# A change to a kernel

A Trainium2 kernel in raw Bass. Each change is traced through the code before it is run; then its result is given, and at the end why.

## The inputs

From the reference program:

~~~python
kernel_name = 'mk_seq_preln_d1_jaxref_r8_da3bb0'
~~~

The reference program's inputs, by name, type and shape:

~~~text
L0_attn_x: float32 [8, 512, 128]
L0_attn_Wq: float32 [128, 128]
L0_attn_bq: float32 [128]
L0_attn_Wk: float32 [128, 128]
L0_attn_bk: float32 [128]
L0_attn_Wv: float32 [128, 128]
L0_attn_bv: float32 [128]
L0_attn_Wo: float32 [128, 128]
L0_attn_bo: float32 [128]
L0_ffn_Wg_s: float32 [256, 128]
L0_ffn_Wu_s: float32 [256, 128]
L0_ffn_Wd_s: float32 [128, 256]
L0_ffn_Wg: float32 [8, 256, 128]
L0_ffn_Wu: float32 [8, 256, 128]
L0_ffn_Wd: float32 [8, 128, 256]
L0_ffn_Wr: float32 [8, 128]
L0_ffn_rb: float32 [8]
~~~

## The kernel

This version passes the check below. Parts that the changes do not touch are left out, as marked.

~~~python
from contextlib import ExitStack
import numpy as np
import concourse.bass as bass
from concourse import mybir
ALU = mybir.AluOpType
ACT = mybir.ActivationFunctionType
AX = mybir.AxisListType
F32 = mybir.dt.float32
F16 = mybir.dt.float16
U32 = mybir.dt.uint32
I32 = mybir.dt.int32
P = 128
ROWS, SEQ, DM = 8, 512, 128
HEADS, DK = 16, 8
GROUPS, PER = 4, 4
TT = SEQ // P
EXP, HID, CH = 9, 256, 2
ROUTED = EXP - 1
PAD = ROUTED + 6
# ... lines 20 to 24 left out
SIN_SCALE = -float(np.nextafter(np.float32(2.0 * np.pi / GRID), np.float32(0.0)))
# ... lines 26 to 33 left out
XSCALE, WSCALE = 256.0, 64.0
HSCALE = 16.0
UNSCALE = 1.0 / (XSCALE * WSCALE)
DOWN_UNSCALE = 1.0 / (HSCALE * WSCALE)
# ... lines 38 to 40 left out
SLOTS = 2 * GROUPS * TT
# ... lines 42 to 45 left out
TAIL = ROWS * SLOTS
# ... lines 47 to 51 left out
S_COPYO, S_OUT, S_RES, S_STATS2, S_AGGR2, S_POW2, S_APPLY2, S_XHI, S_XLO = 3, 6, 7, 8, 9, 9, 11, 14, 15
S_XT2, S_COPYX2, S_ROUTE, S_LOGIT, S_TANH, S_TOP, S_CHOOSE = 16, 17, 19, 20, 20, 21, 22
S_PREFIX, S_DISPATCH, S_SCATTER = 23, 24, 27
# ... lines 55 to 98 stand in the diff
            slots.append(a)
        a += 1
    return tiles, slots
TILES, GU_SLOT = plan()
NT = len(TILES)
# ... lines 104 to 109 left out
D_SLOT = down_slots()
HID_SLOT = GU_SLOT
ROUTED_TILES = [i for i, tile in enumerate(TILES) if tile[0] == SPARSE]
RANK = {i: r for r, i in enumerate(ROUTED_TILES)}
D_MAIN = sum(a < TAIL + 2 for a in D_SLOT)
GU_MAIN = sum(a < TAIL + 2 for a in GU_SLOT)
LAST_TILE = {}
for _i, _tile in enumerate(TILES):
    LAST_TILE[_tile[:2]] = _i
END = D_SLOT[-1] + 1
# ... lines 120 to 132 stand in the diff
Y_SLOT = [D_SLOT[i] + 1 for i in ROUTED_TILES]
LAST_RANK = [RANK[LAST_TILE[SPARSE, g]] for g in range(len(ROUTE_GROUPS))]
def gather_slots():
    taken = {scatter_slot(g, k) for g in range(len(ROUTE_GROUPS)) for k in range(SCATTERS[g])}
    out = []
    for g in range(len(ROUTE_GROUPS)):
        a, mine = Y_SLOT[LAST_RANK[g]] + 6, []
        while len(mine) < SCATTERS[g]:
            if a not in taken:
                mine.append(a)
                taken.add(a)
            a += 1
        out.append(mine)
    return out
GATHER_SLOT = gather_slots()
GATHERS_BEFORE = [sum(SCATTERS[:g]) for g in range(len(ROUTE_GROUPS))]
def combine_slot(g, row):
# ... lines 150 to 156 stand in the diff
LO_DVE = [i for i in HI_ACT if HID_SLOT[i] + 1 in _gathering or GATHER_SLOT[-1][-1] <= HID_SLOT[i] <= GATHER_SLOT[-1][-1] + 3]
HI_DVE = [i for i in range(NT) if i not in HI_ACT]
LO_POOL = [i for i in range(NT) if i not in LO_DVE]
LO_SLOT = [a + 1 if i in HI_ACT else a for i, a in enumerate(HID_SLOT)]
Y_ACT = [i for i in ROUTED_TILES if D_SLOT[i] >= TAIL + 2]
READ_DVE = [i for i in range(NT) if i not in Y_ACT]
def at(slots):
    found = {}
    for i, a in enumerate(slots):
        found.setdefault(a, []).append(i)
# ... lines 167 to 173 stand in the diff
def scatters_at(a):
    return [(g, k // (2 * TT), k // 2 % TT, k % 2) for g in range(len(ROUTE_GROUPS))
            for k in [a - scatter_slot(g, 0)] if 0 <= k < SCATTERS[g]]
def gathers_at(a):
    return [(g, k // (2 * TT), k // 2 % TT, k % 2) for g in range(len(ROUTE_GROUPS))
            for k, slot in enumerate(GATHER_SLOT[g]) if slot == a]
# ... lines 180 to 186 left out
def sine_attention_moe_kernel(nc, x, wq, bq, wk, bk, wv, bv, wo, bo, wgu, wd, wr, rb, ident, out):
    with ExitStack() as ctx:
        def sb(name, shape, dt=F32):
            return ctx.enter_context(nc.sbuf_tensor(name, shape, dt))
        def ps(name, shape):
            return ctx.enter_context(nc.psum_tensor(name, shape, F32))
        def sem(name):
            return ctx.enter_context(nc.semaphore(name))
        def sems(name, n):
            return [sem(f"{name}{i}") for i in range(n)]
        def dram(name, shape, dt):
            return nc.dram_tensor(name, shape, dt, kind="Internal").ap()
# ... lines 199 to 222 left out
        q_parts, k_parts, k_minus = (sb(n, [P, 2, SEQ], F16) for n in ("q_parts", "k_parts", "k_minus"))
        o_t = sb("o_t", [P, SEQ])
        x_pack = [sb(f"x_pack{i}", [P, TT, 2 * DM], F16) for i in range(4)]
        x2_t = [sb(f"x2_t{i}", [P, 2 * SEQ], F16) for i in range(TURNED)]
        first_q, first_k = (x2_t[i][:, :].rearrange("p (h t) -> p h t", h=2) for i in range(2))
        put_q_hi, put_q_lo, put_k_hi, put_k_lo = (
# ... lines 229 to 235 stand in the diff
        hid_lo = [sb(f"hid_lo{i}", [P, HID], F16) for i in range(HB)]
        y_sb = [sb(f"y_sb{i}", [P, DM]) for i in range(YR)]
        y_back = sb("y_back", [P, MAXN * 2 + SCATTERS[-1], DM])
        stage = [y_back[:, :, :].rearrange("p t n -> p (t n)")[:, i * WCOLS:(i + 1) * WCOLS] for i in range(2)]
        zeros = sb("zeros", [P, 2 * DM], F16)
        logit, tanh_z = sb("logit", [P, TT, ROUTED]), sb("tanh_z", [P, TT, ROUTED])
        prob, rest = sb("prob", [P, TT, PAD]), sb("rest", [P, TT, PAD])
        top8, wanted = sb("top8", [P, TT, 8]), sb("wanted", [P, TT, 8])
        mask = [sb(f"mask{i}", [P, MAXN + 1, ROUTED], F16) for i in range(2)]
        weight = [sb(f"weight{i}", [P, MAXN, ROUTED]) for i in range(2)]
        place = [[sb(f"place{i}{c}", [P, MAXN], U32) for c in "ab"] for i in range(len(ROUTE_GROUPS))]
        share = [[sb(f"share{i}{c}", [P, MAXN]) for c in "ab"] for i in range(len(ROUTE_GROUPS))]
        expert = [sb(f"expert{i}", [P, MAXT], I32) for i in range(len(ROUTE_GROUPS))]
        spread, whole = sb("spread", [P, ROUTED]), sb("whole", [P, ROUTED])
        scan = [sb(f"scan{i}", [P, 2 * ROUTED]) for i in range(4)]
        before = sb("before", [P, ROUTED])
        pos, chosen = sb("pos", [P, MAXN, ROUTED]), sb("chosen", [P, MAXN, ROUTED])
        far, both = sb("far", [P, MAXN]), sb("both", [P, MAXN])
        is_far, far_w, near_w = (sb(n, [P, MAXN, ROUTED]) for n in ("is_far", "far_w", "near_w"))
        tile_no, started, passed = sb("tile_no", [P, MAXT]), sb("started", [P, MAXT, ROUTED]), sb("passed", [P, MAXT])
# ... lines 256 to 263 stand in the diff
        magic_step, magic_rows, bias_ready = sem("magic_step"), sem("magic_rows"), sem("bias_ready")
        staged, w_hi_ready, w_split = sems("staged", 2), sem("w_hi_ready"), sem("w_split")
        stats_done, mv_done, var_ready, rstd_ready = (
            sems(n, 2) for n in ("stats_done", "mv_done", "var_ready", "rstd_ready"))
        xn_ready, xs_ready, x_hi_ready, pack_ready = (sem(n) for n in ("xn_ready", "xs_ready", "x_hi_ready", "pack_ready"))
        res_ready = sem("res_ready")
        xt1_done, xt_ready = sem("xt1_done"), sem("xt_ready")
        q_done, k_done, v_done = sem("q_done"), sem("k_done"), sem("v_done")
        qf_ready, kf_ready, v_ready = sem("qf_ready"), sem("kf_ready"), sem("v_ready")
        q_hi_ready, k_hi_ready = sem("q_hi_ready"), sem("k_hi_ready")
        q_split, k_split, k_negated = sem("q_split"), sem("k_split"), sem("k_negated")
        q_stored, k_stored = sem("q_stored"), sem("k_stored")
        puts_clear, puts_ready, put_done = sem("puts_clear"), sem("puts_ready"), sem("put_done")
        q_placed, k_placed, q_loaded, k_loaded = sem("q_placed"), sem("k_placed"), sem("q_loaded"), sem("k_loaded")
        scored, sined, summed = sem("scored"), sem("sined"), sem("summed")
        o_ready, y_done, x1_done = sem("o_ready"), sem("y_done"), sem("x1_done")
        xt2_done, x2t_ready = sem("xt2_done"), sem("x2t_ready")
        r_done, logit_ready, tanh_ready = sem("r_done"), sem("logit_ready"), sem("tanh_ready")
        top_step, mask_ready, weight_ready = sem("top_step"), sem("mask_ready"), sem("weight_ready")
        ranked, pos_ready, place_step, places_ready, experts_ready, shares_ready = (
            sem(n) for n in ("ranked", "pos_ready", "place_step", "places_ready", "experts_ready", "shares_ready"))
        cleared, scattered, gathered = sem("cleared"), sem("scattered"), sems("gathered", 3)
        xt_loaded, y_stored = sems("xt_loaded", XT), sems("y_stored", YR)
# ... lines 287 to 292 stand in the diff
            return x_all[:, (b * TT + t) * DM:(b * TT + t + 1) * DM]
        block = ctx.enter_context(nc.Block())
        def gu_bank(i):
            return g_banks[i % BANKS] if i >= GU_MAIN else g_ps[:, :]
        def d_bank(i):
            return (d_banks[i % BANKS] if i >= D_MAIN else d_ps[:, :])[:, 0:DM]
        def own(e):
            return ROUTED if e == 0 else e - 1
        def wait_hi(engine, i):
            if i in HI_ACT:
                engine.wait_ge(hi_by_act, HI_ACT.index(i) + 1)
            else:
                engine.wait_ge(hi_by_dve, HI_DVE.index(i) + 1)
        def wait_lo(engine, i):
            if i in LO_DVE:
                engine.wait_ge(lo_by_dve, LO_DVE.index(i) + 1)
            else:
                engine.wait_ge(lo_by_pool, LO_POOL.index(i) + 1)
        def wait_read(engine, i):
            if i in Y_ACT:
                engine.wait_ge(y_copied, Y_ACT.index(i) + 1)
            else:
                engine.wait_ge(d_read, READ_DVE.index(i) + 1)
        def back_rows(g, row):
            return 2 * MAXN if g == len(ROUTE_GROUPS) - 1 else row * 2 * TT
        def gathers_of(g, row):
            return gathered[2 if g == len(ROUTE_GROUPS) - 1 else row]
        def scattered_by(g):
            return 16 * (GATHERS_BEFORE[g] + SCATTERS[g])
        @block.sync
        def _(sync):
            x_tiles = x.rearrange("b (t p) d -> p b t d", p=P)
            out_rows = out.rearrange("b (t p) d -> p b t d", p=P)
# ... lines 326 to 334 left out
            def store_q(n):
                sync.wait_ge(q_split, n + 1)
                hi, lo = (q_parts[:, i:i + 1, :] for i in range(2))
                sync.dma_start(q_four[:, 0:2], hi.broadcast_to([P, 2, SEQ])).then_inc(q_stored, 16)
                sync.dma_start(q_four[:, 2:4], lo.broadcast_to([P, 2, SEQ])).then_inc(q_stored, 16)
                sync.dma_start(q_three[:, 0:2], hi.broadcast_to([P, 2, SEQ])).then_inc(q_stored, 16)
                sync.dma_start(q_three[:, 2:3], lo).then_inc(q_stored, 16)
# ... lines 342 to 355 left out
            def stage_weights(e):
                if e >= 2:
                    sync.wait_ge(w_split, e - 1)
                mine = stage[e % 2]
# ... lines 360 to 389 stand in the diff
            sync.dma_start(bo_s[:, :], bo.partition_broadcast(P)).then_inc(ld_small, 16)
            sync.dma_start(rb_s[:, :], rb.partition_broadcast(P)).then_inc(ld_small, 16)
# ... lines 392 to 394 left out
            for a in range(END + 1):
                b, s = divmod(a, SLOTS)
                ahead = s - FIRST_SHIFT if b == 0 else s
                for r in ROWS_AT.get(a, ()):
                    load_rows(r)
                for r in Y_AT.get(a, ()):
                    store_y(r)
                if s == 2 and b + 2 < ROWS:
# ... lines 403 to 409 stand in the diff
                        store_q(b + 1)
                    if ahead == S_LOADQ:
# ... lines 412 to 416 left out
                e = prep_at(a - 2)
                if e is not None and e + 2 < EXP:
# ... lines 419 to 428 stand in the diff
                sync.wait_ge(y_stored[i], 16 * len(range(i, len(ROUTED_TILES), YR)))
        @block.tensor
        def _(pe):
# ... lines 432 to 445 left out
            def project_k(n, bank):
                if n:
                    pe.wait_ge(qf_ready, n + 1)
                if n >= 2:
                    pe.wait_ge(x1_done, n - 1)
# ... lines 451 to 458 left out
            def scores(b, u):
# ... lines 460 to 466 left out
                if b or u >= 2:
                    pe.wait_ge(sined, b * SLOTS + u - 1)
# ... lines 469 to 510 left out
            def route(j):
                pe.wait_ge(x2t_ready, j + 1)
                x_t = x2_t[j % TURNED]
                for t in range(TT):
                    here = r_ps[:, t * ROUTED:(t + 1) * ROUTED]
                    hi, lo = (x_t[:, half * SEQ + t * P:half * SEQ + (t + 1) * P] for half in range(2))
# ... lines 517 to 521 left out
            def ranks(g):
                last = ROUTE_GROUPS[g][-1]
                t0 = token_tile(g, ROUTE_GROUPS[g][0], 0)
                picked = mask[g % 2]
                pe.wait_ge(mask_ready, last + 1)
                pe.wait_ge(logit_ready, last + 1)
                pe.matmul(r_ps[:, t0 * ROUTED:(MAXN + 1) * ROUTED], upper[:, :],
                          picked[:, t0:MAXN + 1, :].rearrange("p t e -> p (t e)"), start=True, stop=False, skip_group_check=True)
                for t in range(t0, MAXN):
                    later = MAXN - t
                    mm = pe.matmul(r_ps[:, (t + 1) * ROUTED:(MAXN + 1) * ROUTED].rearrange("p (t e) -> p t e", e=ROUTED), ones[:, :],
                                   picked[:, t:t + 1, :].broadcast_to([P, later, ROUTED]),
                                   start=False, stop=(later == 1), skip_group_check=True)
                mm.then_inc(ranked, 1)
            place_of = {}
            def look_up(g, first, end):
                pe.wait_ge(experts_ready, g + 1)
                _, found = nc.values_load_multi_w_load_instructions(
                    expert[g][0:1, first:end], engines=[mybir.EngineType.PE], min_val=0, max_val=(ROUTED - 1) * P,
                    skip_runtime_bounds_check_because="tile_experts clamps the table")
# ... lines 542 to 557 stand in the diff
                pe.wait_ge(w_split, 1 if kind == SHARED else EXP)
                if i >= GU_MAIN + BANKS - 1:
                    pe.wait_ge(hid_ready, i - BANKS + 1)
                elif i:
                    pe.wait_ge(hid_ready, min(i, GU_MAIN))
                bank = gu_bank(i)
                for c in range(2 * CH):
                    here = bank[:, c * P:(c + 1) * P]
# ... lines 566 to 569 left out
                mm.then_inc(gu_done, 1)
            def down(i):
# ... lines 572 to 576 left out
                here = d_bank(i)
                for c in range(CH):
                    hi, lo = (half[i % HB][:, c * P:(c + 1) * P] for half in (hid_hi, hid_lo))
# ... lines 580 to 607 left out
            for a in range(END + 1):
                b, s = divmod(a, SLOTS)
                tail = a - TAIL
# ... lines 611 to 640 left out
                if 1 <= b < ROWS:
                    if s == S_OUT:
                        project_out(b - 1)
                    if s == S_XT2:
# ... lines 645 to 651 stand in the diff
                if tail == E_XT2:
# ... lines 653 to 658 stand in the diff
                act.wait_ge(xt1_done, n + 1)
                if n:
                    act.wait_ge(v_done, n)
                act.activation(xn_t[:, :], r_ps[:, :], ACT.Copy).then_inc(xt_ready, 1)
            def scale_q(n, bank):
# ... lines 664 to 666 left out
                act.activation(qf[:, :], bank, ACT.Identity, bias=bqs[:, 0:1], scale=float(QSCALE)).then_inc(qf_ready, 1)
            def scale_k(n, bank):
# ... lines 669 to 671 left out
                act.activation(kf[:, :], bank, ACT.Identity, bias=bks[:, 0:1], scale=KSCALE).then_inc(kf_ready, 1)
            def sine(b, u):
                k = u // 2
                act.wait_ge(scored, b * SLOTS + u + 1)
                if b or k >= RING:
                    act.wait_ge(summed, b * UNITS + k - RING + 1)
                act.activation(attn[k % RING][:, 2 * (u % 2):2 * (u % 2) + 2, :], score[u % 2][:, :, :], ACT.Sin,
                               scale=SIN_SCALE).then_inc(sined, 1)
# ... lines 680 to 684 left out
            def copy_x2(j):
                act.wait_ge(xt2_done, j + 1)
                act.activation(x2_t[j % TURNED][:, :], r_ps[:, :].bitcast(F16), ACT.Copy).then_inc(x2t_ready, 1)
            def tanh_half(j):
                act.wait_ge(logit_ready, j + 1)
                act.activation(tanh_z[:, :, :], logit[:, :, :], ACT.Tanh, scale=0.5).then_inc(tanh_ready, 1)
            def silu(i):
                act.wait_ge(gu_done, i + 1)
                if i >= 2:
                    act.wait_ge(hid_ready, i - 1)
                act.activation(gate[i % 2][:, :], gu_bank(i)[:, 0:HID], ACT.Silu, scale=UNSCALE).then_inc(gate_ready, 1)
            def hidden_hi(i):
                act.wait_ge(hid_ready, i + 1)
                act.wait_ge(down_done, i - HB + 1)
                act.activation(hid_hi[i % HB][:, :], hid[i % HR][:, :], ACT.Copy).then_inc(hi_by_act, 1)
            def copy_y(i):
                r = RANK[i]
                act.wait_ge(down_done, i + 1)
                if r >= YR:
                    act.wait_ge(y_stored[r % YR], 16 * (r // YR))
# ... lines 705 to 721 left out
            for a in range(END + 1):
                b, s = divmod(a, SLOTS)
                tail = a - TAIL
# ... lines 725 to 756 left out
        def _(dve):
# ... lines 758 to 812 left out
            def k_neg(n):
                dve.wait_ge(k_split, n + 1)
                dve.tensor_scalar(k_minus[:, :, :], k_parts[:, :, :], -1.0, None, ALU.mult).then_inc(k_negated, 1)
# ... lines 816 to 820 left out
            def place_keys(pair, bank):
                dve.wait_ge(put_done, 1 + pair if pair < 2 else 2 * pair + 1)
                dve.tensor_scalar(keys[0][:, pair, :], bank, k_rest[:, 0:1], None, ALU.add).then_inc(k_placed, 1)
            def place_queries(pair, bank):
                dve.wait_ge(put_done, 2 * pair + 2)
                dve.tensor_scalar(queries[0][:, pair, :], bank, q_rest[:, 0:1], None, ALU.add).then_inc(q_placed, 1)
# ... lines 827 to 837 left out
            def residual(j):
                dve.wait_ge(y_done, j + 1)
                dve.wait_ge(res_ready, j + 1)
                dve.tensor_tensor(x_row(j), r_ps[:, :], x_row(j), ALU.add).then_inc(x1_done, 1)
                dve.wait_ge(x1_done, j + 1)
            def pack_hi(j):
                dve.wait_ge(xs_ready, 2 * j + 2)
                if j == 0:
                    dve.wait_ge(consts, 3)
                if j >= 4:
                    dve.wait_ge(scattered, scattered_by(GROUP_OF[j - 4]))
                    dve.wait_ge(xt2_done, j - 3)
                dve.tensor_copy(x_pack[j % 4][:, :, 0:DM], xs[:, :, :]).then_inc(x_hi_ready, 1)
            def pack_lo(j):
                dve.wait_ge(x_hi_ready, j + 1)
                mine = x_pack[j % 4]
                dve.tensor_tensor(mine[:, :, DM:2 * DM], xs[:, :, :], mine[:, :, 0:DM], ALU.subtract).then_inc(pack_ready, 1)
            def logits(j):
                dve.wait_ge(r_done, j + 1)
                bias = rb_s[:, :].unsqueeze(1).broadcast_to([P, TT, ROUTED])
                dve.scalar_tensor_tensor(out=logit[:, :, :], in0=r_ps[:, 0:TT * ROUTED].rearrange("p (t e) -> p t e", t=TT),
                                         scalar=UNSCALE, in1=bias, op0=ALU.mult, op1=ALU.add).then_inc(logit_ready, 1)
            def top_two(j):
                step = 4 * j
                dve.wait_ge(tanh_ready, j + 1)
                dve.tensor_scalar(prob[:, :, 0:ROUTED], tanh_z[:, :, :], 0.5 * DOWN_UNSCALE, 0.5 * DOWN_UNSCALE, ALU.mult, ALU.add).then_inc(top_step, 1)
                dve.wait_ge(top_step, step + 1)
                for t in range(TT):
                    ins = dve.max(top8[:, t, :], prob[:, t, 0:ROUTED])
                ins.then_inc(top_step, 1)
# ... lines 868 to 883 stand in the diff
                dve.wait_ge(place_step, 13 * g + k)
            def parts(g):
                t0 = token_tile(g, ROUTE_GROUPS[g][0], 0)
                tiles, n = slice(t0, MAXN), MAXN - t0
                dve.wait_ge(ranked, g + 1)
                dve.tensor_scalar(spread[:, :], r_ps[:, MAXN * ROUTED:(MAXN + 1) * ROUTED], 63.5, 1.0 / P, ALU.add, ALU.mult).then_inc(place_step, 1)
                settle(g, 1)
                dve.tensor_scalar(whole[:, :], spread[:, :], TO_WHOLE, None, ALU.add).then_inc(place_step, 1)
                settle(g, 2)
                dve.tensor_scalar(scan[0][:, ROUTED:], whole[:, :], TO_WHOLE, None, ALU.subtract).then_inc(place_step, 1)
                settle(g, 3)
                for k in range(3):
                    dve.tensor_tensor(scan[k + 1][:, ROUTED:], scan[k][:, ROUTED:], scan[k][:, ROUTED - (1 << k):2 * ROUTED - (1 << k)], ALU.add).then_inc(place_step, 1)
                    settle(g, 4 + k)
                dve.tensor_tensor(before[:, :], scan[3][:, ROUTED:], scan[0][:, ROUTED:], ALU.subtract).then_inc(place_step, 1)
                settle(g, 7)
                dve.scalar_tensor_tensor(out=pos[:, tiles, :], in0=before[:, :].unsqueeze(1).broadcast_to([P, n, ROUTED]), scalar=float(P),
                                         in1=r_ps[:, t0 * ROUTED:MAXN * ROUTED].rearrange("p (t e) -> p t e", e=ROUTED),
                                         op0=ALU.mult, op1=ALU.add).then_inc(pos_ready, 1)
            def places(g):
                tiles = slice(token_tile(g, ROUTE_GROUPS[g][0], 0), MAXN)
                dve.wait_ge(pos_ready, g + 1)
                dve.scalar_tensor_tensor(out=chosen[:, tiles, :], in0=pos[:, tiles, :], scalar=1.0, in1=mask[g % 2][:, tiles, :],
                                         op0=ALU.add, op1=ALU.mult).then_inc(place_step, 1)
                settle(g, 8)
                dve.tensor_reduce(far[:, tiles], chosen[:, tiles, :], AX.X, ALU.max)
                dve.tensor_reduce(both[:, tiles], chosen[:, tiles, :], AX.X, ALU.add).then_inc(place_step, 1)
                settle(g, 9)
                dve.scalar_tensor_tensor(out=place[g][0][:, tiles], in0=both[:, tiles], scalar=-1.0, in1=far[:, tiles],
                                         op0=ALU.add, op1=ALU.subtract)
                dve.tensor_scalar(place[g][1][:, tiles], far[:, tiles], -1.0, None, ALU.add).then_inc(places_ready, 1)
            def tile_experts(g):
                nt = GTILES[g]
                ends = scan[3][0:1, ROUTED:].unsqueeze(1).broadcast_to([1, nt, ROUTED])
                dve.tensor_tensor(started[0:1, 0:nt, :], ends, tile_no[0:1, 0:nt].unsqueeze(2).broadcast_to([1, nt, ROUTED]), ALU.is_le).then_inc(place_step, 1)
                settle(g, 10)
                dve.tensor_reduce(passed[0:1, 0:nt], started[0:1, 0:nt, :], AX.X, ALU.add).then_inc(place_step, 1)
                settle(g, 11)
                dve.tensor_scalar(expert[g][0:1, 0:nt], passed[0:1, 0:nt], float(ROUTED - 1), float(P), ALU.min, ALU.mult).then_inc(experts_ready, 1)
            def shares(g):
                t0 = token_tile(g, ROUTE_GROUPS[g][0], 0)
                tiles, n = slice(t0, MAXN), MAXN - t0
                w = weight[g % 2][:, tiles, :]
                dve.tensor_tensor(is_far[:, tiles, :], chosen[:, tiles, :], far[:, tiles].unsqueeze(2).broadcast_to([P, n, ROUTED]), ALU.is_equal).then_inc(place_step, 1)
                settle(g, 12)
                dve.tensor_tensor(far_w[:, tiles, :], is_far[:, tiles, :], w, ALU.mult).then_inc(place_step, 1)
                settle(g, 13)
                dve.tensor_tensor(near_w[:, tiles, :], w, far_w[:, tiles, :], ALU.subtract).then_inc(shares_ready, 1)
                dve.tensor_reduce(share[g][1][:, tiles], far_w[:, tiles, :], AX.X, ALU.add)
                dve.wait_ge(shares_ready, 2 * g + 1)
                dve.tensor_reduce(share[g][0][:, tiles], near_w[:, tiles, :], AX.X, ALU.add).then_inc(shares_ready, 1)
            def hidden(i):
                dve.wait_ge(gate_ready, i + 1)
                if i >= HR:
                    wait_lo(dve, i - HR)
                dve.scalar_tensor_tensor(out=hid[i % HR][:, :], in0=gu_bank(i)[:, HID:2 * HID], scalar=UNSCALE * HSCALE, in1=gate[i % 2][:, :],
                                         op0=ALU.mult, op1=ALU.mult).then_inc(hid_ready, 1)
# ... lines 941 to 943 left out
                if i >= HB:
                    dve.wait_ge(down_done, i - HB + 1)
                dve.tensor_copy(hid_hi[i % HB][:, :], hid[i % HR][:, :]).then_inc(hi_by_dve, 1)
            def hidden_lo(i):
# ... lines 948 to 954 stand in the diff
                    r = RANK[i]
                    if r >= YR:
# ... lines 957 to 970 stand in the diff
                    dve.wait_ge(gathers_of(g, row), 16 * 2 * TT * (1 if g == len(ROUTE_GROUPS) - 1 else g + 1))
                    wait_read(dve, LAST_TILE[SHARED, j])
# ... lines 973 to 975 left out
                for t in range(TT):
                    tile = token_tile(g, j, t)
# ... lines 978 to 987 left out
            dve.tensor_tensor(magic_back[:, :], id_s[:, BACK_ROW:BACK_ROW + 1], id_s[:, 64 + BACK_ROW:64 + BACK_ROW + 1], ALU.add).then_inc(magic_step, 1)
# ... lines 989 to 991 left out
            dve.tensor_scalar(two_back[:, :], magic_back[:, :], TWO_BACK_K, None, ALU.mult).then_inc(magic_step, 1)
# ... lines 993 to 997 left out
            dve.scalar_tensor_tensor(out=magic[:, :], in0=magic_sum[:, :], scalar=TWO_MAGIC_K, in1=two_back[:, :],
                                     op0=ALU.mult, op1=ALU.subtract).then_inc(magic_step, 1)
# ... lines 1000 to 1018 left out
            for a in range(END + 1):
                b, s = divmod(a, SLOTS)
                tail = a - TAIL
# ... lines 1022 to 1057 left out
                if b + 2 < ROWS:
# ... lines 1059 to 1061 left out
                    if s == S_AGGR1:
                        norm_aggr(b + 2, 0)
                    if s in (S_APPLY1, S_APPLY1 + 1):
# ... lines 1065 to 1071 stand in the diff
                        norm_stats(j, 1)
                    if s == S_AGGR2:
                        norm_aggr(j, 1)
# ... lines 1075 to 1100 left out
                if tail == E_XHI:
                    pack_hi(ROWS - 1)
                if tail == E_XLO:
                    pack_lo(ROWS - 1)
                if tail == E_LOGIT:
                    logits(ROWS - 1)
                if tail == E_TOP:
# ... lines 1108 to 1113 stand in the diff
                for g, row in combines_at(a):
                    combine(g, row, 0)
# ... lines 1116 to 1118 left out
        def _(pool):
# ... lines 1120 to 1122 left out
            def add_bo(n):
                pool.wait_ge(xn_ready, 2 * n + 2)
                row = x_row(n).rearrange("p (t d) -> p t d", t=TT)
                pool.tensor_tensor(row, row, bo_s[:, :].unsqueeze(1).broadcast_to([P, TT, DM]), ALU.add).then_inc(res_ready, 1)
            def weights_hi(e):
                pool.wait_ge(staged[e % 2], 32 * (e // 2 + 1))
                for k in range(PIECES):
                    ins = pool.tensor_scalar(w_hi[k][:, own(e), :], stage[e % 2][:, k * P:(k + 1) * P], WSCALE, 1.0, ALU.mult, ALU.mult)
                ins.then_inc(w_hi_ready, 1)
            def hidden_lo(i):
                wait_hi(pool, i)
                pool.tensor_tensor(hid_lo[i % HB][:, :], hid[i % HR][:, :], hid_hi[i % HB][:, :], ALU.subtract).then_inc(lo_by_pool, 1)
            def scatter(g, row, t, c):
                j = ROUTE_GROUPS[g][row]
# ... lines 1137 to 1144 stand in the diff
                tile = token_tile(g, j, t)
                if (row, t, c) == (0, 0, 0):
                    for i in range(YR):
# ... lines 1148 to 1154 stand in the diff
            pool.memset(vals[1][:, :, :], 0.0).then_inc(consts, 1)
            pool.wait_ge(consts, 1)
# ... lines 1157 to 1172 left out
            pool.tensor_scalar(id16[:, :], id_s[:, :], 1.0, 1.0, ALU.mult, ALU.mult).then_inc(consts, 1)
            pool.wait_ge(ld_r, 16)
            pool.tensor_scalar(wr64[:, :], wr_s[:, :], WSCALE, 1.0, ALU.mult, ALU.mult).then_inc(table_step, 1)
            pool.wait_ge(table_step, 1)
            pool.tensor_scalar(wr_hi[:, :], wr64[:, :], 1.0, 1.0, ALU.mult, ALU.mult).then_inc(table_step, 1)
# ... lines 1178 to 1227 left out
~~~

## The check

Each version is built for the chip and then run in the instruction-level simulator with its race detector on. The run must end, and the outputs must be finite and agree with the reference within bounds. A version can fail by a data race, a semaphore race, a deadlock, NaN or inf, wrong values, a read of memory that it has not written, or a refusal by the build. The simulator fills memory that was never written with NaN and refuses most reads of bytes that still belong to an earlier tile. The race detector takes semaphore waits and drains, with what follows from them, as order. Queue order serves between TensorE's matmuls and transposes, except in the row-tile case below; on another engine it does not order a compute instruction's write after an earlier compute instruction's read, whatever the distance. It also counts as data races, when nothing orders them, two engines on one PSUM bank and 32-partition quadrant, reads included; two matmuls from different row tiles of one tiling mode into one bank and quadrant; and two Pool instructions in which different Q7 cores both read or both write the same 16 partitions, the cores being counted from each operand's start partition. A wait on an engine's compute instruction covers its earlier compute instructions. Most reads of SBUF or PSUM bytes last written under another tensor's name are refused, padding included.

## Change 1, to the kernel above

~~~diff
--- before.py
+++ after.py
@@ -55,44 +55,39 @@
 E_COPYO, E_OUT, E_RES, E_POW2, E_APPLY2, E_XHI, E_XLO = 1, 3, 3, 4, 5, 7, 8
 E_XT2, E_COPYX2, E_ROUTE, E_LOGIT, E_TANH, E_TOP, E_CHOOSE = 10, 10, 12, 12, 12, 13, 14
 E_TILES = 13
+E_PREFIX, E_DISPATCH, E_SCATTER = 15, 16, 18
 PLACE_AT = {1: 2, 3: 3, 9: 4, 11: 5, 17: 6, 19: 7}
 FIRST_SHIFT = 2
 PREP_FIRST, PREP_EVERY = 12, 4
-ROUTE_GROUPS = [(0, 1), (2, 3), (4, 5), (6,)]
-DENSE = 7
+ROUTE_GROUPS = [(0, 1), (2, 3), (4, 5), (6,), (7,)]
 GROUP_OF = {j: g for g, rows in enumerate(ROUTE_GROUPS) for j in rows}
 GTILES = [2 * TT * len(rows) + ROUTED - 1 for rows in ROUTE_GROUPS]
 MAXT = max(GTILES)
 MAXN = TT * max(len(rows) for rows in ROUTE_GROUPS)
-XT, HR, HB, YR = 5, 5, 8, 6
+XT, HR, HB, YR = 3, 5, 8, 6
 BATCH = 6
 BANKS = 3
 def token_tile(g, j, t):
     return MAXN - TT * len(ROUTE_GROUPS[g]) + TT * ROUTE_GROUPS[g].index(j) + t
 def scatter_slot(g, k):
-    return SLOTS * (ROUTE_GROUPS[g][-1] + 1) + S_SCATTER + k
+    last = ROUTE_GROUPS[g][-1]
+    return TAIL + E_SCATTER + k if last == ROWS - 1 else SLOTS * (last + 1) + S_SCATTER + k
 SCATTERS = [2 * TT * len(rows) for rows in ROUTE_GROUPS]
-SHARED, SPARSE, FULL = "shared", "sparse", "full"
+SHARED, SPARSE = "shared", "sparse"
 def plan():
-    shared = [(SLOTS * (j + 1) + S_COPYX2 + 3, (SHARED, j, t, None)) for j in range(ROWS - 1) for t in range(TT)]
-    sparse = [(scatter_slot(g, SCATTERS[g]) + 8, (SPARSE, g, i, None)) for g in range(len(ROUTE_GROUPS)) for i in range(GTILES[g])]
+    shared = [(TAIL + E_TILES if j == ROWS - 1 else SLOTS * (j + 1) + S_COPYX2 + 3, (SHARED, j, t)) for j in range(ROWS) for t in range(TT)]
+    sparse = [(scatter_slot(g, SCATTERS[g]) + 8, (SPARSE, g, i)) for g in range(len(ROUTE_GROUPS)) for i in range(GTILES[g])]
     tiles, slots = [], []
     for a in range(SLOTS + 1, TAIL, 2):
         queue = sparse if sparse and sparse[0][0] <= a else shared
         if queue and queue[0][0] <= a:
             tiles.append(queue.pop(0)[1])
             slots.append(a)
-    late = [tile for _, tile in shared]
-    dense = [(SHARED, DENSE, t, None) for t in range(TT)] + [(FULL, DENSE, t, e) for t in range(TT) for e in range(ROUTED)]
     a = TAIL
-    while sparse or late or dense:
+    while sparse or shared:
         ready = sparse and sparse[0][0] <= a
-        other = not ready or (a - TAIL) % 3 == 0
-        if late and other:
-            tiles.append(late.pop(0))
-            slots.append(a)
-        elif a >= TAIL + E_TILES and dense and other:
-            tiles.append(dense.pop(0))
+        if shared and shared[0][0] <= a and (not ready or (a - TAIL) % 8 == 0):
+            tiles.append(shared.pop(0)[1])
             slots.append(a)
         elif ready:
             tiles.append(sparse.pop(0)[1])
@@ -120,13 +115,16 @@
 def batches():
     return [(g, a, min(a + BATCH, GTILES[g])) for g in range(len(ROUTE_GROUPS)) for a in range(0, GTILES[g], BATCH)]
 BATCHES = batches()
+LOADS = [range(RANK[TILES.index((SPARSE, g, k))], RANK[TILES.index((SPARSE, g, min(k + 1, GTILES[g] - 1)))] + 1)
+         for g in range(len(ROUTE_GROUPS)) for k in range(0, GTILES[g], 2)]
+LOAD_OF = {r: n for n, ranks in enumerate(LOADS) for r in ranks}
 def row_slots():
     out = []
-    for r, i in enumerate(ROUTED_TILES):
-        g = TILES[i][1]
+    for n, ranks in enumerate(LOADS):
+        g = TILES[ROUTED_TILES[ranks[0]]][1]
         a = scatter_slot(g, SCATTERS[g]) + 1
-        if r >= XT:
-            a = max(a, GU_SLOT[ROUTED_TILES[r - XT]] + 1)
+        if n >= XT:
+            a = max(a, GU_SLOT[ROUTED_TILES[LOADS[n - XT][-1]]] + 1)
         out.append(max(a, out[-1]) if out else a)
     return out
 ROW_SLOT = row_slots()
@@ -150,7 +148,7 @@
     last = GATHER_SLOT[g][2 * TT * (row + 1) - 1]
     if g == len(ROUTE_GROUPS) - 1:
         return last + 6
-    return max(last + 8, TAIL + 16) if last + 8 >= TAIL else last + 8
+    return max(last + 8, TAIL + 24) if last + 8 >= TAIL else last + 8
 END = max(END, combine_slot(len(ROUTE_GROUPS) - 1, 0) + 3)
 HI_ACT = [i for i, a in enumerate(HID_SLOT) if a >= TAIL + 2]
 _gathering = {a for slots in GATHER_SLOT for a in slots}
@@ -167,7 +165,7 @@
     return found
 GU_AT, D_AT, HID_AT, LO_AT = at(GU_SLOT), at(D_SLOT), at(HID_SLOT), at(LO_SLOT)
 ROWS_AT, Y_AT = at(ROW_SLOT), at(Y_SLOT)
-BATCH_AT = at([GU_SLOT[TILES.index((SPARSE, g, first, None))] - 1 for g, first, _ in BATCHES])
+BATCH_AT = at([GU_SLOT[TILES.index((SPARSE, g, first))] - 1 for g, first, _ in BATCHES])
 TURNED = 6
 for _j in range(ROWS - TURNED):
     assert GU_SLOT[LAST_TILE[SHARED, _j]] < SLOTS * (_j + TURNED + 1) + S_XT2
@@ -229,7 +227,7 @@
             x_pack[i][:, :, :].rearrange("p t n -> p (t n)").rearrange("p (j m) -> p j m", j=PAIRS) for i in range(4))
         q_rest, k_rest = sb("q_rest", [P, 1]), sb("k_rest", [P, 1])
         w_hi, w_lo = ([sb(f"{n}{k}", [P, EXP, P], F16) for k in range(PIECES)] for n in ("w_hi", "w_lo"))
-        xt = [sb(f"xt{i}", [P, 2, P], F16) for i in range(XT)]
+        xt = [sb(f"xt{i}", [P, 2, 2 * P], F16) for i in range(XT)]
         gate = [sb(f"gate{i}", [P, HID]) for i in range(2)]
         hid = [sb(f"hid{i}", [P, HID]) for i in range(HR)]
         hid_hi = [sb(f"hid_hi{i}", [P, HID], F16) for i in range(HB)]
@@ -256,8 +254,8 @@
         lane = sb("lane", [P, P])
         q_three, k_three = (dram(n, (P, 3, SEQ), F16) for n in ("q_three", "k_three"))
         q_four, k_four = (dram(n, (P, 4, SEQ), F16) for n in ("q_four", "k_four"))
-        x_sorted = [dram(f"x_sorted{i}", (MAXT * P, 2 * DM), F16) for i in range(2)]
-        y_sorted = [dram(f"y_sorted{i}", (MAXT * P, DM), F32) for i in range(2)]
+        x_sorted = [dram(f"x_sorted{i}", (MAXT * P, 2 * DM), F16) for i in range(3)]
+        y_sorted = [dram(f"y_sorted{i}", (MAXT * P, DM), F32) for i in range(3)]
         ld_x0, ld_x1, ld_x, ld_id, ld_qk, ld_wv, ld_small, ld_wo, ld_r = (
             sem(n) for n in ("ld_x0", "ld_x1", "ld_x", "ld_id", "ld_qk", "ld_wv", "ld_small", "ld_wo", "ld_r"))
         zeroed, lanes, consts, table_step = sem("zeroed"), sem("lanes"), sem("consts"), sem("table_step")
@@ -287,6 +285,8 @@
         gu_done, gate_ready, hid_ready, hi_by_dve, hi_by_act, lo_by_pool, lo_by_dve, down_done, d_read, y_copied = (
             sem(n) for n in ("gu_done", "gate_ready", "hid_ready", "hi_by_dve", "hi_by_act", "lo_by_pool", "lo_by_dve", "down_done", "d_read", "y_copied"))
         half_summed, combined, out_stored = sem("half_summed"), sem("combined"), sem("out_stored")
+        def sorted_at(g):
+            return 2 if g == len(ROUTE_GROUPS) - 1 else g % 2
         def x_row(b):
             return x_all[:, b * TT * DM:(b + 1) * TT * DM]
         def x_tile(b, t):
@@ -360,30 +360,29 @@
                 sync.dma_start(mine[:, 0:2 * HID], wgu[e]).then_inc(staged[e % 2], 16)
                 sync.dma_start(mine[:, 2 * HID:].rearrange("p (c n) -> p c n", c=CH),
                                wd[e].rearrange("(c p) n -> p c n", p=P)).then_inc(staged[e % 2], 16)
-            def load_rows(r):
-                _, g, tile, _ = TILES[ROUTED_TILES[r]]
+            def load_rows(n):
+                ranks = LOADS[n]
+                _, g, tile = TILES[ROUTED_TILES[ranks[0]]]
                 sync.wait_ge(scattered, scattered_by(g))
-                if r >= XT:
-                    sync.wait_ge(gu_done, ROUTED_TILES[r - XT] + 1)
-                sync.dma_start_transpose(xt[r % XT][:, :, :], x_sorted[g % 2][tile * P:(tile + 1) * P, :]).then_inc(xt_loaded[r % XT], 16)
+                if n >= XT:
+                    sync.wait_ge(gu_done, ROUTED_TILES[LOADS[n - XT][-1]] + 1)
+                sync.dma_start_transpose(xt[n % XT][:, :, 0:len(ranks) * P],
+                                         x_sorted[sorted_at(g)][tile * P:(tile + len(ranks)) * P, :]).then_inc(xt_loaded[n % XT], 16)
             def clear(i):
                 sync.wait_ge(zeroed, 1)
                 sync.dma_start(x_sorted[i].rearrange("(t p) n -> p t n", p=P),
                                zeros[:, :].unsqueeze(1).broadcast_to([P, MAXT, 2 * DM])).then_inc(cleared, 16)
             def store_y(r):
                 i = ROUTED_TILES[r]
-                _, g, tile, _ = TILES[i]
-                if tile == 0 and g >= 2:
+                _, g, tile = TILES[i]
+                if tile == 0 and 2 <= g < len(ROUTE_GROUPS) - 1:
                     for row in range(len(ROUTE_GROUPS[g - 2])):
                         sync.wait_ge(gathered[row], 16 * 2 * TT * (g - 1))
                 wait_read(sync, i)
-                sync.dma_start(y_sorted[g % 2][tile * P:(tile + 1) * P, :], y_sb[r % YR][:, :]).then_inc(y_stored[r % YR], 16)
+                sync.dma_start(y_sorted[sorted_at(g)][tile * P:(tile + 1) * P, :], y_sb[r % YR][:, :]).then_inc(y_stored[r % YR], 16)
             def store_row(j, count):
                 sync.wait_ge(combined, count)
                 sync.dma_start(out_rows[:, j], x_row(j).rearrange("p (t d) -> p t d", t=TT)).then_inc(out_stored, 16)
-            def store_last(t):
-                wait_read(sync, TILES.index((FULL, DENSE, t, ROUTED - 1)))
-                sync.dma_start(out_rows[:, DENSE, t], x_tile(DENSE, t)).then_inc(out_stored, 16)
             load_x(0, ld_x0)
             sync.dma_start(wv_s[:, :], wv).then_inc(ld_wv, 16)
             sync.dma_start(bv_s[:, :], bv.partition_broadcast(P)).then_inc(ld_small, 16)
@@ -403,7 +402,7 @@
                     load_x(b + 2, ld_x)
                 if a in (PREP_FIRST - 6, PREP_FIRST - 4):
                     stage_weights((a - PREP_FIRST + 6) // 2)
-                if a in (SLOTS + 16, SLOTS + 18):
+                if a in (SLOTS + 16, SLOTS + 18, SLOTS + 20):
                     clear((a - SLOTS - 16) // 2)
                 if b + 1 < ROWS:
                     if ahead == S_STOREQ:
@@ -419,10 +418,7 @@
                     stage_weights(e + 2)
                 for g, row in combines_at(a - 2):
                     store_row(ROUTE_GROUPS[g][row], combined_rows(g, row))
-                for t in range(TT):
-                    if D_SLOT[TILES.index((FULL, DENSE, t, ROUTED - 1))] == a:
-                        store_last(t)
-            sync.wait_ge(out_stored, 16 * (ROWS - 1 + TT))
+            sync.wait_ge(out_stored, 16 * ROWS)
             sync.wait_ge(q_stored, 64 * (ROWS - 1))
             sync.wait_ge(k_stored, 64 * (ROWS - 1))
             for i in range(YR):
@@ -542,16 +538,17 @@
                 for k, value in enumerate(found):
                     place_of[g, first + k] = value
             def piece(i, part):
-                kind, row, t, e = TILES[i]
+                kind, row, t = TILES[i]
                 if kind == SPARSE:
                     return part[:, :, :].rearrange("p e n -> p (e n)")[:, bass.ds(place_of[row, t], P)]
-                return part[:, own(e + 1 if kind == FULL else 0), :]
+                return part[:, own(0), :]
             def gate_up(i):
-                kind, row, t, e = TILES[i]
+                kind, row, t = TILES[i]
                 if kind == SPARSE:
-                    r = RANK[i]
-                    pe.wait_ge(xt_loaded[r % XT], 16 * (r // XT + 1))
-                    hi, lo = xt[r % XT][:, 0, :], xt[r % XT][:, 1, :]
+                    n = LOAD_OF[RANK[i]]
+                    first = (RANK[i] - LOADS[n][0]) * P
+                    pe.wait_ge(xt_loaded[n % XT], 16 * (n // XT + 1))
+                    hi, lo = (xt[n % XT][:, half, first:first + P] for half in range(2))
                 else:
                     pe.wait_ge(x2t_ready, row + 1)
                     hi, lo = (x2_t[row % TURNED][:, half * SEQ + t * P:half * SEQ + (t + 1) * P] for half in range(2))
@@ -645,7 +642,7 @@
                         xt2(b - 1)
                     if s == S_ROUTE:
                         route(b - 1)
-                    if s == S_PREFIX and b - 1 in GROUP_OF and ROUTE_GROUPS[GROUP_OF[b - 1]][-1] == b - 1:
+                    if s == S_PREFIX and ROUTE_GROUPS[GROUP_OF[b - 1]][-1] == b - 1:
                         ranks(GROUP_OF[b - 1])
                 if tail == E_OUT:
                     project_out(ROWS - 1)
@@ -653,6 +650,8 @@
                     xt2(ROWS - 1)
                 if tail == E_ROUTE:
                     route(ROWS - 1)
+                if tail == E_PREFIX:
+                    ranks(len(ROUTE_GROUPS) - 1)
         @block.scalar
         def _(act):
             def copy_xt(n):
@@ -868,16 +867,15 @@
                 dve.wait_ge(top_step, step + 2)
                 dve.tensor_copy(wanted[:, :, 0:2], top8[:, :, 0:2]).then_inc(top_step, 1)
             def choose(j):
-                g = GROUP_OF.get(j, len(ROUTE_GROUPS))
-                t0 = token_tile(g, j, 0) if j in GROUP_OF else 0
+                g = GROUP_OF[j]
+                t0 = token_tile(g, j, 0)
                 step = 4 * j
                 dve.wait_ge(top_step, step + 3)
                 for t in range(TT):
                     ins = dve.match_replace(rest[:, t, :], wanted[:, t, :], prob[:, t, :], -2.0)
                 ins.then_inc(top_step, 1)
                 dve.wait_ge(top_step, step + 4)
-                if j in GROUP_OF:
-                    dve.tensor_scalar(mask[g % 2][:, t0:t0 + TT, :], rest[:, :, 0:ROUTED], -1.5, None, ALU.is_lt).then_inc(mask_ready, 1)
+                dve.tensor_scalar(mask[g % 2][:, t0:t0 + TT, :], rest[:, :, 0:ROUTED], -1.5, None, ALU.is_lt).then_inc(mask_ready, 1)
                 dve.scalar_tensor_tensor(out=weight[g % 2][:, t0:t0 + TT, :], in0=rest[:, :, 0:ROUTED], scalar=-1.5,
                                          in1=prob[:, :, 0:ROUTED], op0=ALU.is_lt, op1=ALU.mult).then_inc(weight_ready, 1)
             def settle(g, k):
@@ -948,7 +946,7 @@
                 wait_hi(dve, i)
                 dve.tensor_tensor(hid_lo[i % HB][:, :], hid[i % HR][:, :], hid_hi[i % HB][:, :], ALU.subtract).then_inc(lo_by_dve, 1)
             def read_down(i):
-                kind, row, t, e = TILES[i]
+                kind, row, t = TILES[i]
                 dve.wait_ge(down_done, i + 1)
                 here = d_bank(i)
                 if kind == SPARSE:
@@ -957,14 +955,8 @@
                         dve.wait_ge(y_stored[r % YR], 16 * (r // YR))
                     dve.tensor_copy(y_sb[r % YR][:, :], here).then_inc(d_read, 1)
                     return
-                if kind == FULL:
-                    dve.wait_ge(weight_ready, ROWS)
-                    wait_read(dve, TILES.index((FULL, row, t, e - 1) if e else (SHARED, row, t, None)))
-                    scale = weight[len(ROUTE_GROUPS) % 2][:, t, e:e + 1]
-                else:
-                    dve.wait_ge(x1_done, row + 1)
-                    scale = DOWN_UNSCALE
-                dve.scalar_tensor_tensor(out=x_tile(row, t), in0=here, scalar=scale, in1=x_tile(row, t), op0=ALU.mult, op1=ALU.add).then_inc(d_read, 1)
+                dve.wait_ge(x1_done, row + 1)
+                dve.scalar_tensor_tensor(out=x_tile(row, t), in0=here, scalar=DOWN_UNSCALE, in1=x_tile(row, t), op0=ALU.mult, op1=ALU.add).then_inc(d_read, 1)
             def combine(g, row, c):
                 j = ROUTE_GROUPS[g][row]
                 if c == 0:
@@ -1065,7 +1057,7 @@
                         norm_first(b + 2, (0, 1) if s == S_APPLY1 else (2, 3))
                 if 1 <= b < ROWS:
                     j = b - 1
-                    last = j in GROUP_OF and ROUTE_GROUPS[GROUP_OF[j]][-1] == j
+                    last = ROUTE_GROUPS[GROUP_OF[j]][-1] == j
                     if s == S_RES:
                         residual(j)
                     if s == S_STATS2:
@@ -1108,6 +1100,14 @@
                     top_two(ROWS - 1)
                 if tail == E_CHOOSE:
                     choose(ROWS - 1)
+                if tail == E_DISPATCH:
+                    parts(len(ROUTE_GROUPS) - 1)
+                if tail == E_DISPATCH + 1:
+                    places(len(ROUTE_GROUPS) - 1)
+                if tail == E_DISPATCH + 2:
+                    tile_experts(len(ROUTE_GROUPS) - 1)
+                if tail == E_DISPATCH + 7:
+                    shares(len(ROUTE_GROUPS) - 1)
                 e = prep_at(a - 1)
                 if e is not None:
                     split_weights(e)
@@ -1137,8 +1137,8 @@
                 tile = token_tile(g, j, t)
                 if (row, t, c) == (0, 0, 0):
                     pool.wait_ge(places_ready, g + 1)
-                    pool.wait_ge(cleared, 32)
-                pool.indirect_dma_start(out=x_sorted[g % 2], out_offset=bass.IndirectOffsetOnAxis(ap=place[g][c][:, tile:tile + 1], axis=0),
+                    pool.wait_ge(cleared, 48)
+                pool.indirect_dma_start(out=x_sorted[sorted_at(g)], out_offset=bass.IndirectOffsetOnAxis(ap=place[g][c][:, tile:tile + 1], axis=0),
                                         in_=x_pack[j % 4][:, t, :], in_offset=None).then_inc(scattered, 16)
             def gather(g, row, t, c):
                 j = ROUTE_GROUPS[g][row]
@@ -1148,7 +1148,7 @@
                         pool.wait_ge(y_stored[i], 16 * len(range(i, LAST_RANK[g] + 1, YR)))
                     if 0 < g < len(ROUTE_GROUPS) - 1:
                         pool.wait_ge(combined, combined_rows(g - 1, len(ROUTE_GROUPS[g - 1]) - 1))
-                pool.indirect_dma_start(out=y_back[:, back_rows(g, row) + 2 * t + c, :], out_offset=None, in_=y_sorted[g % 2],
+                pool.indirect_dma_start(out=y_back[:, back_rows(g, row) + 2 * t + c, :], out_offset=None, in_=y_sorted[sorted_at(g)],
                                         in_offset=bass.IndirectOffsetOnAxis(ap=place[g][c][:, tile:tile + 1], axis=0)).then_inc(gathers_of(g, row), 16)
             pool.memset(minus_half[:, :], -0.5)
             pool.memset(vals[0][:, :, :], 0.0)
~~~

### Trace

**Step 1. Hunks in order.**
- Constants: tail slots `E_PREFIX, E_DISPATCH, E_SCATTER = 15, 16, 18`; row 7 becomes routed group 4; the FULL (dense) tiles go; `XT` 5 to 3; `scatter_slot` and `plan` change.
- `LOADS`/`LOAD_OF`, `row_slots`: transposing loads take two tiles each.
- `combine_slot` floor moves from TAIL+16 to TAIL+24.
- `xt` is `[P, 2, 2*P]`; `x_sorted`, `y_sorted` get a third buffer, selected by `sorted_at`.
- Sync: `load_rows`, `store_y`, a third `clear`, `store_last` removed, final `out_stored` count.
- PE: `piece`, `gate_up`, and `ranks(4)` in the tail on `r_ps`.
- DVE: `choose` always writes a mask, `read_down` loses FULL, group 4 gets `parts`/`places`/`tile_experts`/`shares`.
- Pool: `cleared` 48, `sorted_at` in scatter and gather.

**Step 2. Schedule by hand.** SLOTS = 2*4*4 = 32, TAIL = 256, MAXN = 8, GTILES = 23, 23, 23, 15, 15. Sparse tiles become ready at 115, 179, 243, 258 (251+8-1+8) and 290 (274+8+8). Before TAIL: g0 takes 115..159, g1 179..223, g2 243..255 (7 tiles). Shared rows 0 to 5 fit in the gaps. Tail: shared at 256, 264, 272, 280, 288, 296, 304; g2 ends at 274, g3 runs 275..291, g4 292..308, and the last shared tile goes at 309. The row 7 shared tiles start at 288, past TAIL+13. Every tile is placed and the loop ends.

**Step 3. Paired loads.** For 23 tiles, k = 22 gives `range(R22, R22+1)`, one tile; otherwise two consecutive ranks, since sparse is a FIFO. Source rows reach `(tile+len)*P` <= 23*128, in bounds. The destination is `[128, 2, len*128]` and the source `[len*128, 256]`: element counts match, dtype is F16, rows are a multiple of 16, and starts are 32-byte aligned, which meets the constraints the Trainium skill states under "DMA Transpose (X-bar)". The one-tile case writes a strided half of `xt`; whether the builder refuses it is not visible.

**Step 4. Can an xt buffer be overwritten early?** Load 3 waits `gu_done >= ROUTED_TILES[LOADS[0][-1]] + 1`, covering both tiles of load 0. PE waits `xt_loaded[n % XT], 16 * (n // XT + 1)`: load 0 waits 16, load 3 waits 32. Load 3 is issued only after the matmuls that waited for 16, so increments do not mix. PE takes `first` = 0 or 128. The load slot is not before GU of the last tile of load n-3 plus one, and it lies before load n's first tile. No cycle arises.

**Step 5. x_sorted.** Scatter(2) and scatter(3) reuse buffers 0 and 1. The last g1 gate_up is at 223, and PE `ranks(3)` at 247 precedes `places_ready` 4; the loads of g1 are therefore complete through `xt_loaded` before scatter(3). Group 4 uses buffer 2, cleared at slot 52 by `clear(2)`: (52-48)//2 = 2. Three clears give 48, and Pool waits 48.

**Step 6. y_sorted.** `store_y` for g = 2, 3 waits `gathered[row] >= 16*8*(g-1)`, that is 128 and 256. Group 1 has two rows, so `gathered[1]` reaches 256. Group 4 has buffer 2 alone. Only 15 of its 23 tiles get written; are unwritten rows gathered? 1024 pairs split over 8 experts need at most 15 tiles, and the gather names rows by `place`, so only written rows are named.

**Step 7. Gathered counts and y_back.** Group 3 now uses `gathered[0]` and rows 0..7; `combine(3,0)` waits 16*8*4 = 512, supplied by groups 0..3. Its gather waits `combined` for the last row of group 2, since 0 < 3 < 4. Group 4 uses `gathered[2]`, wait 128, and rows 16..23 of 24. The weight stage takes 1536 columns, rows 0..11 only, so rows 16..23 have no second user.

**Step 8. Could gather(3) deadlock Pool?** `down_slots` is left out; with a few slots of delay, g2's 16 gathers lie near 285..300, its combines near 300 and 308, and g3's gathers near 303..310. Pool thus stops near 303 for a DVE instruction at 308. DVE before 308 could need `lo_by_pool`. But `LO_DVE` takes each late tile with `HID_SLOT[i] + 1 in _gathering`, so no low-half work sits in Pool among those slots. `combine(2,1)` needs g2's gathers, row 5's shared tile and `shares_ready` 6. Gather(2), near 285, follows `combine(1,1)` at max(267 or so, 280). The floor at TAIL+24 does not invert that order.

**Step 9. r_ps in the tail.** `ranks(4)` waits `mask_ready >= 8`, now raised by all eight `choose` calls, and `logit_ready >= 8`, which covers the DVE read of route's result. It covers columns 32..71 of `r_ps`. `parts(4)` waits `ranked >= 5`. `r_ps` already served `xt2` at TAIL+10, after the spare banks came into use at TAIL+2; the bank lists are left out.

**Step 10. DVE scratch.** Group 4 uses `mask[0]` and `weight[0]`, last used by group 2. `parts(2)` waited for `ranked` 3, so PE's mask reads are over. The 13 increments per group hold: 7 in parts, 2 in places, 2 in tile_experts, 2 in shares; bases 0, 13, 26, 39, 52. Is `far_w` still read by the unsignalled share reduce when group 4 writes it? Later settled instructions cover it. `place`, `share`, `expert` scale with `len(ROUTE_GROUPS)`, and `tile_experts(4)` at 274 precedes the first lookup at 291.

**Step 11. x_pack.** `pack_hi(7)` writes buffer 3, waiting for `scattered_by(GROUP_OF[3])` and `xt2_done` 4. Scatter of row 7 follows `places_ready` 5, later on DVE than `pack_lo(7)`.

**Step 12. Removed FULL path.** Its `weight_ready` wait goes; `shares(4)` reads weight after `settle(g, 12)`, later than the write. Row 7's result is now shared tiles plus `combine(4,0)`, which waits `wait_read` on `LAST_TILE[SHARED, 7]`. END is at least the combine slot plus 3, so `store_row` at plus 2 is reached. Final count: 16*8.

**Step 13. Resources.** `xt` grows from 2560 to 3072 bytes per partition; the small per-group arrays add a few hundred. The total cannot be formed from the printed lines. Three more lookup batches take PE register loads; their lifetime handling is left out.

**Step 14. Weighing.** No certain fault appears. The riskiest new access is group 3's reuse of `y_back` rows 0..7, closed by `if 0 < g < len(ROUTE_GROUPS) - 1: pool.wait_ge(combined, ...)`, with `LO_DVE` keeping that wait from blocking DVE. Remaining doubt: a refusal of the wider transpose, or of registers. The forecast is a pass.

Verdict before the run: it passes the check (chance of passing: 75 in 100).

### Result

The version failed with a semaphore race.

~~~text
SemaphoreRace: Pool (I-12561) increments semaphore 176:scattered from 896 to 912 and is not ordered after SP (I-479)'s wait for it >= 896, which can be met by Pool (I-12492) (incremented it to 784), Pool (I-12495) (incremented it to 800), Pool (I-12500) (incremented it to 816), Pool (I-12503) (incremented it to 832), Pool (I-12508) (incremented it to 848), Pool (I-12513) (incremented it to 864), Pool (I-12518) (incremented it to 880), Pool (I-12521) (incremented it to 896) and also by Pool (I-12495) (incremented it to 800), Pool (I-12500) (incremented it to 816), Pool (I-12503) (incremented it to 832), Pool (I-12508) (incremented it to 848), Pool (I-12513) (incremented it to 864), Pool (I-12518) (incremented it to 880), Pool (I-12521) (incremented it to 896) and this update: on hardware the wait may pass after either.
~~~

## Trying a fix

The `SCATTERS` are 16, 16, 16, 8, 8, so `scattered_by(3)` is 16 * 56 = 896. SP's wait is the one in `load_rows` for group 3; Pool's increment from 896 to 912 is the first scatter of group 4, which the change added at TAIL + 18 = 274. Earlier groups were ordered through PE: a `gate_up` of the previous group waits for `xt_loaded` before `ranks` leads to `places_ready`. `ranks(4)` stands at 271, but the first `gate_up` of group 3 is at 275. So nothing orders the new increment after SP's wait or after the eight counted scatters. DMAs sharing Pool's queue do not order each other's increments of one semaphore for a wait on it. One repair is to supply that order. Pool can wait for the previous group's full count before its next group, without depending on SP's loads; this covers every group.

~~~diff
--- before.py
+++ after.py
@@ -1139,4 +1139,6 @@
                     pool.wait_ge(places_ready, g + 1)
                     pool.wait_ge(cleared, 48)
+                    if g:
+                        pool.wait_ge(scattered, scattered_by(g - 1))
                 pool.indirect_dma_start(out=x_sorted[sorted_at(g)], out_offset=bass.IndirectOffsetOnAxis(ap=place[g][c][:, tile:tile + 1], axis=0),
                                         in_=x_pack[j % 4][:, t, :], in_offset=None).then_inc(scattered, 16)
~~~

After Pool has seen 896, every group 4 increment is ordered after the increments that SP's wait counts, which is enough even if SP waits later. The wait needs only scatters that Pool already issued, so it adds no cycle, buffer or count. The `gathered` and `y_stored` reuses have such waits already. What remains is a second fault hidden behind this one, such as a bank or slot conflict in the unprinted tail lines. Chance of passing: 82 in 100.

The patched version passed the check.

The run confirms that the added wait removes the reported race and that no second fault shows; the patched version was not run on a chip. The patch cures the fault. Group 4's scatters can no longer start while group 3's are in flight. For groups 1 to 3 the same wait adds nothing needed, since PE already gave that order. The whole of the change is kept, and the printed lines show no other place to mend.

## Why change 1 failed

The rule that decides is that an increment which a wait did not count is safe when it is ordered after that wait, or after the increments that the wait counted. Group 4's first scatter had neither order.

A chip can be harmed. The Trainium skill's page "DMA: Bandwidth & Descriptors" says that two DMAs in flight on one semaphore can satisfy a wait before the earlier has landed. The transpose could then read stale `x_sorted[1]` rows; this was not tried on a chip.

In the earlier kernel group 3 was the last to scatter, so no increment followed its final count.

The trace in hindsight. No step examined the count of `scattered` at 896; step 11 named only the wait of `pack_hi(7)` on it. Step 5 counted `gate_up`, `cleared` and `places_ready` for buffer reuse. It used PE's order to place the loads of g1 before scatter(3), but did not ask the same of the loads of group 3 and the scatters of group 4. Step 11 closed with "Scatter of row 7 follows `places_ready` 5", which orders the scatter after `pack_lo(7)` and says nothing of SP's waits. Step 5 noted that group 4 has a separate buffer and did not go on to the semaphore, which stayed shared. Setting group 3's first `gate_up`, at 275, against `ranks(4)`, at 271, would have shown the gap: the PE order that served the earlier groups is missing here, and the load slot 271 lying before the scatter slot 274 orders nothing between SP and Pool.

Step 2 also erred. Group 3's ready slot is `scatter_slot(3, 8) + 8` = 259+8 = 267, not 258, and its own sum 251+8-1+8 gives 266. The slots placed, 275 to 291, still hold, because group 2 occupies the queue until 274.

Step 14 named the `y_back` reuse and doubts about the wide transpose and registers. The runs reported none of these, and the patched version leaves those lines as they were and passes.

To carry over. When a change adds a later producer group to a cumulative DMA semaphore, check for each wait at the old final value that the new group's first increment is ordered after that wait or after the increments that it counts; a separate data buffer does not separate the count.
